# Two transformer layers with quantized gated FFN and mixture of experts

A Trainium2 kernel in raw Bass, and a series of changes to it. Each change is traced through the code, then its result is given.

The kernel runs eight sequences of 512 tokens through two layers on one core: attention and a quantized gated FFN, then attention and nine experts. A prologue, the "ahead" part, prepares the first sequence; seven looped turns then overlap layer 1 of one sequence with layer 0 of the next, and one last turn finishes the eighth sequence. For each layer the sync engine stores the split q and k to `scratch` and `rest`, and loads them back as the row stacks `qs[l]` and `ks[l]`, next to rows that hold the score maxima and rows that GPSIMD's `set_ones` filled. The tensor engine writes PSUM banks handed round by the `ring`, `mxs` and `accs` counters, and the scalar and vector engines read them out. Ordering between engines is by explicit semaphores, whose wait values in the turns are computed from the turn number.

## The inputs

The reference program's inputs, by name, type and shape:

~~~text
L0_attn_x: float32 [8, 512, 128]
L0_attn_w_qkv: float32 [128, 384]
L0_attn_w_out: float32 [128, 128]
L0_attn_b_out: float32 [128]
L0_ffn_w_gate: float32 [352, 128]
L0_ffn_w_up: float32 [352, 128]
L0_ffn_w_down: float32 [128, 352]
L1_attn_Wq: float32 [128, 128]
L1_attn_bq: float32 [128]
L1_attn_Wk: float32 [128, 128]
L1_attn_bk: float32 [128]
L1_attn_Wv: float32 [128, 128]
L1_attn_bv: float32 [128]
L1_attn_Wo: float32 [128, 128]
L1_attn_bo: float32 [128]
L1_ffn_Wr1: float32 [128, 32]
L1_ffn_br1: float32 [32]
L1_ffn_Wr2: float32 [32, 8]
L1_ffn_br2: float32 [8]
L1_ffn_Ws1: float32 [128, 512]
L1_ffn_bs1: float32 [512]
L1_ffn_Ws2: float32 [512, 128]
L1_ffn_bs2: float32 [128]
L1_ffn_We1: float32 [8, 128, 512]
L1_ffn_be1: float32 [8, 512]
L1_ffn_We2: float32 [8, 512, 128]
L1_ffn_be2: float32 [8, 128]
~~~

## The kernel

This version passes the check below. Parts that the changes do not touch are left out, as marked.

~~~python
import concourse.bass as bass
from concourse import mybir
from concourse.alu_op_type import AluOpType as ALU
from contextlib import ExitStack
FP32 = mybir.dt.float32
BF16 = mybir.dt.bfloat16
I32 = mybir.dt.int32
U32 = mybir.dt.uint32
ACT = mybir.ActivationFunctionType
AX = mybir.AxisListType
P = 128
B, T = 8, 512
NT = T // P
NH, HD = 16, 8
NP = 3
NQK = NP * NP - 1
HALF = NQK * HD
VW = HD + 1
HG = 4
NG = NH // HG
NB = NG // 2
F0 = 352
FC = [(0, 128), (128, 128), (256, 96)]
QB = 16
NE, FE = 9, 512
EC = FE // P
EPS = 1e-5
SCALE = 1.0 / float(HD) ** 0.5
NRING, NACC, NMX = 2, 2, 2
NEX = 3
NPAIR = NH * NT // 2
SLOTS = NG * NT
LEAD = 3
XT_SLOT, QK_SLOT, HT_SLOT = 6, 8, 12
# ... lines 35 to 39 left out
TWO_ONES = 1.0 + 127 * 2.0 ** -16
def head(g, j):
    return (g // 2 * HG + j) * 2 + g % 2
def main_rows(u):
    return slice(u * HALF, u * HALF + HALF)
def rest_rows(u):
    return slice(HALF - HD, HALF) if u else slice(HALF, HALF + HD)
def max_row(u, a):
    return HALF - HD - 2 + a if u else HALF + HD + a
def score_rows(u):
    return slice(0, P) if u else slice(0, HALF + HD + 2)
class Ring:
    def __init__(self, banks, ahead, turn, last):
        self.banks = banks
        self.uses = {"ahead": ahead, "turn": turn, "last": last}
        self.index = {part: {name: n for n, name in enumerate(names)} for part, names in self.uses.items()}
    def count(self, part, bank, until=None):
        n = len(self.uses[part]) if until is None else until
        return len(range(bank, n, self.banks))
    def at(self, part, it, name):
        n = self.index[part][name]
        bank = n % self.banks
        before = self.count(part, bank, n)
        if part != "ahead":
            before = it * self.count("turn", bank) + (self.count("ahead", bank) + before)
        return bank, before
    def start(self, part, it, bank):
        return 0 if part == "ahead" else it * self.count("turn", bank) + self.count("ahead", bank)
# ... lines 68 to 79 left out
    def ffn_up(t):
        return [("gate", t), ("up", t)]
    def attention_out(l, after_sums=(), after_oT=(), after_aT=()):
        return [*after_sums, *[("oT", l, t) for t in range(0, NT, 2)], *after_oT, ("aT", l), *after_aT, ("out", l)]
    def turn(last):
        r = [] if last else ["xT0", "q0", "k0"]
        r += ["hT0", "hT1", "hT2", "down"]
        if last:
            r += attention_out(0) + ["xT1"]
        else:
            r += attention_out(0, ["xqT", "v0"], ffn_up(0), ffn_up(1)) + ffn_up(2) + ffn_up(3) + ["xT1"]
        r += ["v1", "q1", "k1", "r1", ("H", 0, 0), "lg"]
        for e in range(NE):
            if e == 3:
                r += ["wT"]
            for c in range(EC):
                if (e, c) == M1_CHUNK:
                    r += ["m1"]
                if (e, c) != (0, 0):
                    r += [("H", e, c)]
        for k in range(SLOTS):
            if k == M0_SLOT and not last:
                r += ["m0"]
            r += [] if last else [("T", *tile) for tile in maxima_of_slot(k)]
        return r + attention_out(1)
    def lead():
        return [("E", 0, k, i) for k in range(LEAD) for i in range(HG // 2)]
# ... lines 107 to 124 left out
def two_layers(nc, x, w_qkv, w_out0, b_out0, w_gate, w_up, w_down, wqT, wkT, wvT, woT, bq, bk, bv, bo,
# ... lines 126 to 128 left out
    with ctx:
        def sb(name, shape, dt=FP32):
            return ctx.enter_context(nc.sbuf_tensor(name, shape, dt))
        def sem(name):
            return ctx.enter_context(nc.semaphore(name))
# ... lines 134 to 175 left out
        NQ = T // QB
# ... lines 177 to 184 left out
        rb = [ctx.enter_context(nc.psum_tensor(f"ring{i}", [P, 512], FP32)) for i in range(NRING)]
        acc = [ctx.enter_context(nc.psum_tensor(f"sums{i}", [P, 512], FP32)) for i in range(NACC)]
        mx = [ctx.enter_context(nc.psum_tensor(f"mx{i}", [P, 2, 512], FP32)) for i in range(NMX)]
# ... lines 188 to 194 left out
        consts_set, vec_set = sem("consts_set"), sem("vec_set")
        fp4_done, ones_set = sem("fp4_done"), sem("ones_set")
        x_in, x_used = sem("x_in"), sem("x_used")
        var_ready = [sem("var_ready0"), sem("var_ready1")]
# ... lines 199 to 202 left out
        scratch_out = sem("scratch_out")
        stack_in = [[sem(f"stack_in{l}_{hp}") for hp in range(NH // 2)] for l in range(2)]
        rest_in = [sem("rest_in0"), sem("rest_in1")]
        nm_row_in = [sem("nm_row_in0"), sem("nm_row_in1")]
        low_rows_in = sem("low_rows_in")
        pv_done = sem("pv_done")
        xq_ready, h_ready = sem("xq_ready"), sem("h_ready")
        lgd_ready, le_ready, gd_ready, e2_ready = sem("lgd_ready"), sem("le_ready"), sem("gd_ready"), sem("e2_ready")
        w9_ready = sem("w9_ready")
        mb_done, o_done = sem("mb_done"), sem("o_done")
        macc_free = sem("macc_free")
        N_WEIGHT_DMAS, N_FP4_DMAS, N_STORES, N_STACK, N_ROWS = 17, 7, 16 * 8, 16 * 4, 16 * 4
        def wait(eng, s, value):
            if type(value) is not int or value > 0:
                eng.wait_ge(s, value)
        def nth(l, b):
            if l == 0:
                return b * 2 if type(b) is not int or b > 0 else 1
            return b * 2 + 3 if type(b) is not int else b * 2 + 2
        def read_out(eng, part, it, name):
            bank, before = ring.at(part, it, name)
            eng.wait_ge(ring_free[bank], before + 1)
        def pair_read_out(eng, part, it, name):
            bank, before = mxs.at(part, it, name)
            eng.wait_ge(mx_free[bank], before + 1)
        def sums_read_out(eng, part, it, name):
            bank, before = accs.at(part, it, name)
            eng.wait_ge(acc_free[bank], before + 2)
        def slots_before(l, b):
            return b * (2 * SLOTS) + l * SLOTS
        def ex_buffer(l, k):
            return (2 + k + (1 - l) * SLOTS) % NEX
        block = ctx.enter_context(nc.Block())
        x_rows, out_rows = x.rearrange("b t c -> (b t) c"), out.rearrange("b t c -> (b t) c")
        @block.sync
        def _(sp):
            for dst, src in [(x_sb[:, :, :], None), (wqkv_sb[:, :], w_qkv), (wo_sb[0][:, :], w_out0), (wo_sb[1][:, :], woT),
# ... lines 240 to 246 left out
                             (b1_sb[:, :], b1), (b2_sb[:, :], b2)]:
                if src is None:
                    sp.dma_start(dst, x[0].rearrange("(t p) c -> p t c", p=P)).then_inc(x_in, 16)
                elif src is w_qkv:
                    sp.dma_start(dst, src).then_inc(qkv0_in, 16)
                else:
                    sp.dma_start(dst, src).then_inc(weights_in, 16)
            registers = []
            def fixed(value):
                if type(value) is int:
                    return value
                register = sp.alloc_register(f"fixed{len(registers)}")
                registers.append(register)
                sp.reg_mov(register, value)
                return sp.snap(register)
            def x_values(b):
                return fixed(b), fixed(b * T)
            def load_x(values):
                used, row = values
                sp.wait_ge(x_used, used)
                sp.wait_ge(xn_ready[0], used)
                sp.dma_start(x_sb[:, :, :], x_rows[bass.ds(row, T), :].rearrange("(t p) c -> p t c", p=P)).then_inc(x_in, 16)
            def stack_values(l, b):
                return fixed(nth(l, b)), fixed(nth(l, b) * N_STORES)
            def store_parts(l, values):
                split, stored = values
                sp.wait_ge(qk_split, split)
                sp.wait_ge(p3_ready, split)
                by_row = scratch[l].rearrange("m h (d n) t -> m (h d) n t", n=NQK)
                last_row = rest[l].rearrange("m h d t -> m (h d) t")
                for i in range(NP):
                    n = slice(NP * i, min(NP * i + NP, NQK))
                    width = n.stop - n.start
                    sp.dma_start(by_row[0, :, n, :], parts[:, i:i + 1, 0, :].broadcast_to([P, width, T])).then_inc(scratch_out, 16)
                    sp.dma_start(by_row[1, :, n, :], parts[:, 0:width, 1, :]).then_inc(scratch_out, 16)
                for m in range(2):
                    sp.dma_start(last_row[m], parts[:, NP - 1, m, :]).then_inc(scratch_out, 16)
                sp.wait_ge(scratch_out, stored)
            def load_stacks(l, first, last):
                for h in range(first, last):
                    for m, dst in ((1, ks[l]), (0, qs[l])):
                        sp.dma_start(dst[main_rows(h % 2), h, :], scratch[l, m, h]).then_inc(stack_in[l][h // 2], 16)
                for m, dst in ((1, ks[l]), (0, qs[l])):
                    for u in range(2):
                        heads = slice(first + u, last, 2)
                        sp.dma_start(dst[rest_rows(u), heads, :], rest[l, m, heads].rearrange("h d t -> d h t")).then_inc(rest_in[l], 16)
            def read_out_values(part, it, name):
                bank, before = ring.at(part, it, name)
                return ring_free[bank], fixed(before + 1)
            def load_max_rows(l, values):
                sp.wait_ge(*values)
                max_rows_of(l, 0, NH, nm_row_in[l])
            def max_rows_of(l, first, last, done):
                for a in range(2):
                    for u in range(2):
                        r = max_row(u, a)
                        sp.dma_start(qs[l][r:r + 1, first + u:last:2, :], nm_hl[u:last - first:2, a, :]).then_inc(done, 16)
            def turn(it, part):
                last = part == "last"
                if not last:
                    next_x, stacks0 = x_values(it + 1), stack_values(0, it + 1)
                    rows0 = read_out_values(part, it, "m0")
                    half_done, all_done = fixed(slots_before(0, it) + SLOTS // 2), fixed(slots_before(1, it))
                stacks1, rows1 = stack_values(1, it), read_out_values(part, it, "m1")
                if not last:
                    load_x(next_x)
                    store_parts(0, stacks0)
                    sp.wait_ge(pv_done, half_done)
                    load_stacks(0, 0, NH // 2)
                    sp.wait_ge(pv_done, all_done)
                    load_stacks(0, NH // 2, NH)
                store_parts(1, stacks1)
                load_stacks(1, 0, NH)
                load_max_rows(1, rows1)
                if not last:
                    load_max_rows(0, rows0)
            sp.wait_ge(ones_set, 4)
            store_parts(0, stack_values(0, 0))
            load_stacks(0, 0, NH // 2)
            load_stacks(0, NH // 2, NH)
            sp.dma_start(w1_sb[:, :, :], w1).then_inc(weights_in, 16)
            sp.dma_start(w2_sb[:, :, :, :], w2).then_inc(weights_in, 16)
            sp.wait_ge(ones_set, 8)
            for name, first, done in (("m0_low", 0, low_rows_in), ("m0_high", NH // 2, nm_row_in[0])):
                sp.wait_ge(*read_out_values("ahead", 0, name))
                max_rows_of(0, first, first + NH // 2, done)
            with sp.Fori(0, B - 1) as it:
                turn(it, "turn")
            turn(B - 1, "last")
        @block.gpsimd
        def _(pool):
            pool.memset(work[:, :], 0.0).then_inc(consts_set, 1)
            pool.memset(ident[:, :], 0.0).then_inc(consts_set, 1)
            pool.dma_start(bo_sb[1][:, :], bo.partition_broadcast(P)).then_inc(macc_free, 16)
            pool.wait_ge(consts_set, 2)
            pool.affine_select(out=ident[:, :], in_=ident[:, :], compare_op=ALU.not_equal, fill=1.0,
                               base=0, pattern=[[-1, P]], channel_multiplier=1).then_inc(consts_set, 1)
            pool.iota(iota8[:, :], pattern=[[1, 8]], base=0, channel_multiplier=0,
                      allow_small_or_imprecise_dtypes=True).then_inc(consts_set, 1)
            pool.memset(minus_half[:, :], -0.5).then_inc(consts_set, 1)
            pool.wait_ge(consts_set, 5)
            def rstd_of(l, b):
                pool.wait_ge(var_ready[l], b + 1)
                pool.tensor_tensor(rstd[:, :], veps[:, :], minus_half[:, :], ALU.pow).then_inc(rstd_ready[l], 1)
            def residual0(b):
                for t in range(NT):
                    last = pool.tensor_tensor(acc0[:, t, :], x_sb[:, t, :], bo_sb[0][:, :], ALU.add)
                last.then_inc(x_used, 1)
            def residual1(b):
                pool.wait_ge(macc_free, b * 16 + 16)
                for t in range(NT):
                    last = pool.tensor_tensor(macc[:, t, :], x1[:, t, :], bo_sb[1][:, :], ALU.add)
                last.then_inc(res_ready, 1)
            def third_part(l, b):
                pool.wait_ge(qk_split, nth(l, b))
                for m in range(2):
                    last = pool.tensor_tensor(parts[:, 2, m, :], qk_f[:, m, :], parts[:, 1, m, :], ALU.subtract)
                last.then_inc(p3_ready, 1)
            def store_out(part, it):
                read_out(pool, part, it, ("out", 1))
                pool.dma_start(out_rows[bass.ds(it * T, T), :].rearrange("(t p) c -> p t c", p=P), macc[:, :, :]).then_inc(macc_free, 16)
            def set_ones(l):
                for n, (rows, first, value) in enumerate([(qs[l][0:HALF], 1, 0.0), (ks[l][0:32], 1, 0.0),
                                                          (ks[l][32:HALF], 1, TWO_ONES), (ks[l][HALF:HALF + 32], 0, TWO_ONES)]):
                    pool.memset(rows[:, first:NH:2, :].bitcast(FP32), value).then_inc(ones_set, 1)
                    pool.wait_ge(ones_set, l * 4 + n + 1)
            rstd_of(0, 0)
            pool.wait_ge(rstd_ready[0], 1)
            set_ones(0)
            third_part(0, 0)
            pool.wait_ge(p3_ready, 1)
            set_ones(1)
            pool.wait_ge(weights_in, 16 * N_WEIGHT_DMAS)
            residual0(0)
            with pool.Fori(0, B - 1) as it:
                rstd_of(0, it + 1)
                third_part(0, it + 1)
                rstd_of(1, it)
                residual0(it + 1)
                residual1(it)
                third_part(1, it)
                store_out("turn", it)
            rstd_of(1, B - 1)
            residual1(B - 1)
            third_part(1, B - 1)
            store_out("last", B - 1)
            pool.wait_ge(macc_free, 16 * B + 16)
        @block.scalar
        def _(act):
            def from_ring(part, it, name):
                bank, before = ring.at(part, it, name)
                act.wait_ge(ring_full[bank], before + 1)
                return rb[bank], ring_free[bank]
            def copy_out(part, it, name, dst, rows=P, width=T):
                bank, free = from_ring(part, it, name)
                act.copy(dst, bank[0:rows, 0:width]).then_inc(free, 1)
            def values0(part, it):
                bank, free = from_ring(part, it, "v0")
                if part != "ahead":
                    act.wait_ge(pv_done, slots_before(1, it))
                act.copy(vs[0][:, :, :, VW:VW + HD].rearrange("p t h d -> p (t h) d"),
                         bank[:, :].rearrange("p (n d) -> p n d", d=HD)).then_inc(free, 1)
            def gates(part, it, t):
                bank, free = from_ring(part, it, ("gate", t))
                if t >= 2:
                    read_out(act, part, it, ("up", t - 2))
                act.activation(sg[:, t % 2, :], bank[:, 0:F0], ACT.Silu).then_inc(free, 1)
            def qk_out(l, part, it, b):
                wait(act, p3_ready, nth(l, b) - 1)
                for m, name in ((0, f"q{l}"), (1, f"k{l}")):
                    bank, free = from_ring(part, it, name)
                    if l == 0:
                        act.copy(qk_f[:, m, :], bank[:, :]).then_inc(free, 1)
                    else:
                        act.activation(qk_f[:, m, :], bank[:, :], ACT.Identity, bias=bqk_sb[:, m:m + 1]).then_inc(free, 1)
            def ffn_hidden(part, it, chunks):
                for c in chunks:
                    n = FC[c][1]
                    copy_out(part, it, f"hT{c}", hqT[0:n, c, :], rows=n)
            def buffer_free(l, b, k):
                if type(b) is not int or slots_before(l, b) + k >= NEX:
                    act.wait_ge(pv_done, slots_before(l, b) + (k - (NEX - 1)))
            def exponentials(l, part, it, b, k):
                if l == 1 and k == 1:
                    act.wait_ge(o_done, it * NE + NE)
                elif l == 0 or k >= NEX:
                    buffer_free(l, b, k)
                for i in range(HG // 2):
                    bank, before = mxs.at(part, it, ("E", l, k, i))
                    act.wait_ge(mx_full[bank], before + 1)
                    act.activation(ex[:, ex_buffer(l, k), 2 * i:2 * i + 2, :], mx[bank][:, :, :], ACT.Exp, scale=SCALE).then_inc(mx_free[bank], 1)
            def turn(it, part):
                last = part == "last"
                for k in range(LEAD, SLOTS):
                    if k == XT_SLOT + 1 and not last:
                        copy_out(part, it, "xT0", xnT[0][:, :])
                    if k == QK_SLOT + 1 and not last:
                        qk_out(0, part, it, it + 1)
                    if k == HT_SLOT + 1:
                        ffn_hidden(part, it, (0, 1))
                    if k == HT_SLOT + 3:
                        ffn_hidden(part, it, (2,))
                    exponentials(0, part, it, it, k)
                if last:
                    copy_out(part, it, ("aT", 0), attT[:, :])
                    copy_out(part, it, "xT1", xnT[1][:, :])
                else:
                    copy_out(part, it, "xqT", xqT[:, :])
                    values0(part, it)
                    gates(part, it, 0)
                    copy_out(part, it, ("aT", 0), attT[:, :])
                    gates(part, it, 1)
                    gates(part, it, 2)
                    gates(part, it, 3)
                    copy_out(part, it, "xT1", xnT[1][:, :])
                qk_out(1, part, it, it)
                bank, free = from_ring(part, it, "r1")
                act.activation(r1_sb[:, :], bank[0:32, :], ACT.Relu, bias=br1_sb[:, 0:1]).then_inc(free, 1)
                for e in range(NE):
                    if e == 0:
                        act.wait_ge(pv_done, slots_before(1, it))
                    if e == 3:
                        copy_out(part, it, "wT", w9T[:, :], rows=NE)
                    if e >= 2:
                        act.wait_ge(o_done, it * NE + (e - 1))
                    for c in range(EC):
                        bank, free = from_ring(part, it, ("H", e, c))
                        act.activation(ex[:, e % 2, c, :], bank[:, :], ACT.Silu, bias=b1_sb[:, e * EC + c:e * EC + c + 1]).then_inc(free, 1)
                    if e == 0:
                        act.wait_ge(lgd_ready, it + 1)
                        act.activation(le[:, :, :], le[:, :, :], ACT.Exp).then_inc(le_ready, 1)
                    if e == 1:
                        act.wait_ge(gd_ready, it + 1)
                        act.activation(e2[:, :], e2[:, :], ACT.Tanh, scale=0.25).then_inc(e2_ready, 1)
                for k in range(SLOTS):
                    exponentials(1, part, it, it, k)
                if not last:
                    exponentials(0, part, it, it + 1, 0)
                    exponentials(0, part, it, it + 1, 1)
                copy_out(part, it, ("aT", 1), attT[:, :])
                if not last:
                    exponentials(0, part, it, it + 1, 2)
            act.wait_ge(consts_set, 1)
            for a, w in ((0, w_gate), (3, w_up)):
                for c, (f, n) in enumerate(FC):
                    act.dma_start(work[0:n, (a + c) * P:(a + c + 1) * P], w[f:f + n, :]).then_inc(fp4_in, 16)
            act.dma_start(work[:, 6 * P:6 * P + F0], w_down).then_inc(fp4_in, 16)
            copy_out("ahead", 0, "xT0", xnT[0][:, :])
            qk_out(0, "ahead", 0, 0)
            values0("ahead", 0)
            for name, dst in (("wg", wgT), ("wu", wuT)):
                copy_out("ahead", 0, name, dst[:, :], width=F0)
            bank, free = from_ring("ahead", 0, "wd")
            act.copy(wdT[:, 0:2, :], bank[:, 0:2 * P].rearrange("p (c n) -> p c n", c=2))
            act.copy(wdT[0:FC[2][1], 2, :], bank[0:FC[2][1], 2 * P:3 * P]).then_inc(free, 1)
            copy_out("ahead", 0, "xqT", xqT[:, :])
            for t in range(NT):
                gates("ahead", 0, t)
            for k in range(LEAD):
                exponentials(0, "ahead", 0, 0, k)
            act.wait_ge(weights_in, 16 * N_WEIGHT_DMAS)
            with act.Fori(0, B - 1) as it:
                turn(it, "turn")
            turn(B - 1, "last")
        @block.vector
        def _(dve):
            def from_ring(part, it, name):
                bank, before = ring.at(part, it, name)
                dve.wait_ge(ring_full[bank], before + 1)
                return rb[bank], ring_free[bank]
            def norm_stats(l, b):
                src = x_sb if l == 0 else x1
                if l == 0:
                    dve.wait_ge(x_in, b * 16 + 16)
                for t in range(NT):
                    dve.bn_stats(stats[:, t, :], src[:, t, :])
                dve.drain()
                for t in range(NT):
                    dve.bn_aggr(mv[:, t, :], stats[:, t, :])
                dve.drain()
                dve.tensor_scalar(veps[:, :], mv[:, :, 1], EPS, None, ALU.add).then_inc(var_ready[l], 1)
            def norm_apply(l, b):
                src = x_sb if l == 0 else x1
                dve.wait_ge(rstd_ready[l], b + 1)
                for t in range(NT):
# ... lines 532 to 550 left out
                def each(a):
                    return a[:, 0:nb].unsqueeze(2).broadcast_to([P, nb, QB])
# ... lines 553 to 571 left out
            def quantize_x(b):
                dve.drain()
                quantize(xq[:, :, :].rearrange("p t c -> p (t c)"), xn[0][:, :, :].rearrange("p t c -> p (t c)"), T).then_inc(xq_ready, 1)
            def ffn_up(part, it, t):
                read_out(dve, part, it, ("gate", t))
                bank, free = from_ring(part, it, ("up", t))
                dve.tensor_tensor(h_sb[:, t, :], sg[:, t % 2, :], bank[:, 0:F0], ALU.mult).then_inc(free, 1)
# ... lines 579 to 588 left out
            def tile_maxima(part, it, h, t):
                bank, free = from_ring(part, it, ("T", h, t))
                dve.tensor_reduce(nm[0][:, t, h:h + 1], bank[:, :], AX.X, ALU.max, negate=True).then_inc(free, 1)
            def max_rows(l, part, it, b):
# ... lines 593 to 596 left out
                split_rows(part, it, f"m{l}", NH)
            def split_rows(part, it, name, rows):
                bank, free = from_ring(part, it, name)
                dve.tensor_copy(nm_hl[0:rows, 0, :], bank[0:rows, :])
                dve.drain()
                dve.tensor_tensor(nm_hl[0:rows, 1, :], bank[0:rows, :], nm_hl[0:rows, 0, :], ALU.subtract).then_inc(free, 1)
            def sums_out(l, part, it, n):
                dve.wait_ge(pv_done, slots_before(l, it) + (n + 1) * (2 * NT))
                bank = accs.at(part, it, ("pv", l, n))[0]
                dve.tensor_copy(pv_sb[:, n, :], acc[bank][:, :]).then_inc(acc_free[bank], 1)
# ... lines 607 to 664 left out
                def hidden(t):
                    quantize(h_sb[:, t, :], h_sb[:, t, :], F0).then_inc(h_ready, 1)
# ... lines 667 to 732 left out
            def quantize_weights(n):
                start, width = n * 3 * P, min(3 * P, 6 * P + F0 - n * 3 * P)
                quantize(work[:, start:start + width], work[:, start:start + width], width).then_inc(fp4_done, 1)
# ... lines 736 to 746 left out
            dve.wait_ge(consts_set, 5)
            quantize_weights(0)
            split_qk(0, "ahead", 0, 0)
            quantize_weights(1)
            quantize_weights(2)
            quantize_x(0)
            for pair in range(2):
                maxima(0, "ahead", 0, pair)
            for t in range(NT):
                ffn_up("ahead", 0, t)
                maxima(0, "ahead", 0, t + 2)
            for pair in range(NT + 2, NPAIR):
                if pair == NPAIR // 2 + 2:
                    split_rows("ahead", 0, "m0_low", NH // 2)
                maxima(0, "ahead", 0, pair)
            dve.wait_ge(low_rows_in, N_ROWS)
            split_rows("ahead", 0, "m0_high", NH // 2)
            dve.wait_ge(weights_in, 16 * N_WEIGHT_DMAS)
            with dve.Fori(0, B - 1) as it:
                turn("turn", it)
            turn("last", B - 1)
        @block.tensor
        def _(pe):
            def to_ring(part, it, name):
                bank, before = ring.at(part, it, name)
                wait(pe, ring_free[bank], before)
                return rb[bank], ring_full[bank]
            def transpose_tiles(part, it, name, src, cols=P):
                bank, full = to_ring(part, it, name)
                for t in range(NT):
                    last = pe.transpose(bank[0:cols, t * P:(t + 1) * P], src(t), ident[:, :])
                last.then_inc(full, 1)
            def product(part, it, name, lhsT, rhs, rows=P, width=T):
                bank, full = to_ring(part, it, name)
                pe.matmul(bank[0:rows, 0:width], lhsT, rhs, start=True, stop=True).then_inc(full, 1)
            def token_product(part, it, name, src, w, width=P):
                bank, full = to_ring(part, it, name)
# ... lines 784 to 786 left out
            def norm0(part, it, b):
                pe.wait_ge(xn_ready[0], b + 1)
                transpose_tiles(part, it, "xT0", lambda t: xn[0][:, t, :])
            def qk0(part, it):
                read_out(pe, part, it, "xT0")
                product(part, it, "q0", wqkv_sb[:, 0:P], xnT[0][:, :])
                product(part, it, "k0", wqkv_sb[:, P:2 * P], xnT[0][:, :])
            def v0(part, it):
                token_product(part, it, "v0", xnT[0], wqkv_sb[:, 2 * P:3 * P])
            def quantized_x(part, it, b):
                pe.wait_ge(xq_ready, b + 1)
                transpose_tiles(part, it, "xqT", lambda t: xq[:, t, :])
            def gate(part, it, t):
                if t == 0:
                    read_out(pe, part, it, "xqT")
                product(part, it, ("gate", t), xqT[:, t * P:(t + 1) * P], wgT[:, :], width=F0)
            def up(part, it, t):
                product(part, it, ("up", t), xqT[:, t * P:(t + 1) * P], wuT[:, :], width=F0)
            def ffn_up(part, it, t):
                gate(part, it, t)
                up(part, it, t)
# ... lines 808 to 820 left out
            def to_pair(part, it, name):
                bank, before = mxs.at(part, it, name)
                wait(pe, mx_free[bank], before)
                return mx[bank], mx_full[bank]
            def maxima(l, part, it, b, pair):
                hp, t = pair // NT, pair % NT
                if t == 0:
                    pe.wait_ge(stack_in[l][hp], (b + 1) * N_STACK)
                bank, full = to_pair(part, it, ("M", l, pair))
                products(l, bank[:, 0, :], 2 * hp, t)
                products(l, bank[:, 1, :], 2 * hp + 1, t).then_inc(full, 1)
            def products(l, bank, h, t):
                r = main_rows(h % 2)
                return pe.matmul(bank, qs[l][r, h, t * P:(t + 1) * P], ks[l][r, h, :], start=True, stop=True)
            def tile_maxima(part, it, h, t):
                if (h % 2, t) == (0, 0):
                    pe.wait_ge(stack_in[0][h // 2], (it + 2) * N_STACK)
                bank, full = to_ring(part, it, ("T", h, t))
                products(0, bank[:, :], h, t).then_inc(full, 1)
            def max_rows(l, part, it):
# ... lines 841 to 846 left out
                transpose_tiles(part, it, f"m{l}", lambda t: nm[l][:, t, :], cols=NH)
            def first_max_rows(name, first, last_pair):
                for pair in (last_pair - 1, last_pair):
                    pair_read_out(pe, "ahead", 0, ("M", 0, pair))
                transpose_tiles("ahead", 0, name, lambda t: nm[0][:, t, first:first + NH // 2], cols=NH // 2)
            def to_sums(part, it, name):
                bank, before = accs.at(part, it, name)
                pe.wait_ge(acc_free[bank], before + 1)
            def weighted_sums(l, part, it, k):
                g, s = k // NT, k % NT
                n, q = g // 2, g % 2
                if q == 0 and s == 0:
                    to_sums(part, it, ("pv", l, n))
                bank = accs.at(part, it, ("pv", l, n))[0]
                if l == 1 or k >= LEAD:
                    pair_read_out(pe, part, it, ("E", l, k, HG // 2 - 1))
                else:
                    pe.wait_ge(mx_free[NMX - 1], mxs.start(part, it, NMX - 1) + (k + 1 - LEAD))
                values = vs[l][:, :, :, :].rearrange("p t h c -> p (t h c)")
                for j in range(HG):
                    start = (s * NH + head(g, j)) * (2 * VW) + (1 - q) * VW
                    last = pe.matmul(acc[bank][32 * j:32 * j + 2 * VW, :], values[:, start:start + 2 * VW], ex[:, ex_buffer(l, k), j, :],
                                     start=q == 0 and s == 0, stop=q == 1 and s == NT - 1, tile_position=(0, 32 * j))
                last.then_inc(pv_done, 1)
# ... lines 871 to 878 left out
            def slot_scores(l, part, it, k):
                for i in range(HG // 2):
                    score_pair(l, part, it, k, i)
# ... lines 882 to 906 left out
            def expert_hidden(part, it, e, c):
                product(part, it, ("H", e, c), w1_sb[:, e, c * P:(c + 1) * P], xnT[1][:, :])
            def expert_out(part, it, e, t):
                if t == 0:
                    to_sums(part, it, ("o", e))
                    read_out(pe, part, it, ("H", e, EC - 1))
                bank = accs.at(part, it, ("o", e))[0]
                for c in range(EC):
                    last = pe.matmul(acc[bank][:, t * P:(t + 1) * P], ex[:, e % 2, c, t * P:(t + 1) * P], w2_sb[:, e, c, :],
                                     start=c == 0, stop=c == EC - 1)
                if t == NT - 1:
                    last.then_inc(o_done, 1)
            def turn(part, it):
# ... lines 920 to 937 left out
                if last_turn:
                    attention_out(0, part, it)
                else:
                    attention_out(0, part, it, [lambda: quantized_x(part, it, it + 1), lambda: v0(part, it)],
                                  [lambda: ffn_up(part, it, 0)],
# ... lines 943 to 948 left out
                transpose_tiles(part, it, "xT1", lambda t: xn[1][:, t, :])
                for pair in [] if last_turn else range(NT - 1, M0_IN_PROJECTION):
                    maxima(0, part, it, it + 1, pair)
                read_out(pe, part, it, "xT1")
                token_product(part, it, "v1", xnT[1], wv1_sb[:, :])
                product(part, it, "q1", wq1_sb[:, :], xnT[1][:, :])
                product(part, it, "k1", wk1_sb[:, :], xnT[1][:, :])
                product(part, it, "r1", wr1_sb[:, :], xnT[1][:, :], rows=32)
                expert_hidden(part, it, 0, 0)
                read_out(pe, part, it, "r1")
                token_product(part, it, "lg", r1_sb, wr2_sb[:, :], width=8)
                for e in range(NE):
                    if e == 3:
                        pe.wait_ge(w9_ready, it + 1)
                        transpose_tiles(part, it, "wT", lambda t: w9[:, t, :], cols=NE)
                    for c in range(EC):
                        if (e, c) == M1_CHUNK:
                            max_rows(1, part, it)
                        pairs = [(l, pair) for l, pair in maxima_of_chunk(e, c) if l == 1 or not last_turn]
                        for l, pair in pairs[:len(pairs) // 2]:
                            maxima(l, part, it, it if l else it + 1, pair)
                        if (e, c) != (0, 0):
                            expert_hidden(part, it, e, c)
                        for l, pair in pairs[len(pairs) // 2:]:
                            maxima(l, part, it, it if l else it + 1, pair)
                        if (e, c) == (3, 0):
                            output_biases(part, it)
                        if e >= 1:
                            expert_out(part, it, e - 1, c)
                for t in range(NT // 2):
                    expert_out(part, it, NE - 1, t)
                pe.wait_ge(rest_in[1], (it + 1) * N_STACK)
                pe.wait_ge(nm_row_in[1], it * N_ROWS + N_ROWS)
                slot_scores(1, part, it, 0)
                for t in range(NT // 2, NT):
                    expert_out(part, it, NE - 1, t)
                for k in range(SLOTS):
                    if k == M0_SLOT and not last_turn:
                        max_rows(0, part, it)
                    if k >= 1:
                        slot_scores(1, part, it, k)
                    if not last_turn:
                        for tile in maxima_of_slot(k):
                            tile_maxima(part, it, *tile)
                    if k >= 1:
                        weighted_sums(1, part, it, k - 1)
                if not last_turn:
                    pe.wait_ge(rest_in[0], (it + 2) * (2 * N_STACK))
                    pe.wait_ge(nm_row_in[0], it * N_ROWS + 2 * N_ROWS)
                    slot_scores(0, part, it, 0)
                weighted_sums(1, part, it, SLOTS - 1)
                if last_turn:
                    attention_out(1, part, it)
                else:
                    attention_out(1, part, it, [lambda: score_pair(0, part, it, 1, 0)],
                                  [lambda: score_pair(0, part, it, 1, 1)], [lambda: score_pair(0, part, it, 2, 0)])
                    score_pair(0, part, it, 2, 1)
            pe.wait_ge(consts_set, 5)
            pe.wait_ge(qkv0_in, 16)
            norm0("ahead", 0, 0)
            qk0("ahead", 0)
            v0("ahead", 0)
            pe.wait_ge(vec_set, 1)
            for n, (name, a) in enumerate((("wg", 0), ("wu", 3))):
                pe.wait_ge(fp4_done, n + 1)
                bank, full = to_ring("ahead", 0, name)
                for c, (f, n) in enumerate(FC):
                    last = pe.transpose(bank[:, f:f + n], work[0:n, (a + c) * P:(a + c + 1) * P], ident[0:n, 0:n])
                last.then_inc(full, 1)
            pe.wait_ge(fp4_done, 3)
            bank, full = to_ring("ahead", 0, "wd")
            for c, (f, n) in enumerate(FC):
                last = pe.transpose(bank[0:n, c * P:(c + 1) * P], work[:, 6 * P + f:6 * P + f + n], ident[:, :])
            last.then_inc(full, 1)
            quantized_x("ahead", 0, 0)
            for pair in range(2):
                maxima(0, "ahead", 0, 0, pair)
            read_out(pe, "ahead", 0, "wd")
            for t in range(NT):
                ffn_up("ahead", 0, t)
                maxima(0, "ahead", 0, 0, t + 2)
            for pair in range(NT + 2, NPAIR):
                if pair == NPAIR // 2 + 1:
                    first_max_rows("m0_low", 0, NPAIR // 2 - 1)
                maxima(0, "ahead", 0, 0, pair)
            first_max_rows("m0_high", NH // 2, NPAIR - 1)
            pe.wait_ge(rest_in[0], 2 * N_STACK)
            pe.wait_ge(low_rows_in, N_ROWS)
            for k in range(LEAD):
                slot_scores(0, "ahead", 0, k)
            pe.wait_ge(weights_in, 16 * N_WEIGHT_DMAS)
            with pe.Fori(0, B - 1) as it:
                turn("turn", it)
            turn("last", B - 1)
def kernel(**inputs):
    import numpy as np
    import concourse.bacc as bacc
    from concourse.bass_utils import run_bass_kernel_spmd
    def a(name):
        return np.asarray(inputs[name])
    arrays = {
        "x": a("L0_attn_x"),
        "w_qkv": a("L0_attn_w_qkv"), "w_out0": a("L0_attn_w_out"), "b_out0": a("L0_attn_b_out"),
        "w_gate": a("L0_ffn_w_gate"), "w_up": a("L0_ffn_w_up"), "w_down": a("L0_ffn_w_down"),
        "wqT": a("L1_attn_Wq").T, "wkT": a("L1_attn_Wk").T, "wvT": a("L1_attn_Wv").T, "woT": a("L1_attn_Wo").T,
        "bq": a("L1_attn_bq"), "bk": a("L1_attn_bk"), "bv": a("L1_attn_bv"), "bo": a("L1_attn_bo"),
        "wr1": a("L1_ffn_Wr1"), "br1": a("L1_ffn_br1"), "wr2": a("L1_ffn_Wr2"), "br2": a("L1_ffn_br2"),
        "w1": np.concatenate([a("L1_ffn_Ws1")[None], a("L1_ffn_We1")]).transpose(1, 0, 2),
        "b1": np.concatenate([a("L1_ffn_bs1")[None], a("L1_ffn_be1")]).reshape(NE * EC, P).T,
        "w2": np.concatenate([a("L1_ffn_Ws2")[None], a("L1_ffn_We2")]).reshape(NE, EC, P, P).transpose(2, 0, 1, 3),
        "b2": np.concatenate([a("L1_ffn_bs2")[None], a("L1_ffn_be2")]),
    }
    arrays = {name: np.ascontiguousarray(v) for name, v in arrays.items()}
    nc = bacc.Bacc("TRN2", target_bir_lowering=False, num_devices=1)
    args = {name: nc.dram_tensor(name, v.shape, FP32, kind="ExternalInput").ap() for name, v in arrays.items()}
    scratch = nc.dram_tensor("scratch", (2, 2, NH, HALF, T), BF16, kind="Internal").ap()
    rest = nc.dram_tensor("rest", (2, 2, NH, HD, T), BF16, kind="Internal").ap()
    out = nc.dram_tensor("out", (B, T, P), FP32, kind="ExternalOutput").ap()
    two_layers(nc, **args, scratch=scratch, rest=rest, out=out)
    r = run_bass_kernel_spmd(nc, [arrays], core_ids=[0])
    return r.results[0]["out"]
~~~

## The check

Each version is built for the chip and then run in the instruction-level simulator with its race detector on. The run must end, and the outputs must be finite and agree with the reference within bounds. A version can fail by a data race (a PSUM bank conflict among them), a semaphore race, a deadlock, NaN or inf, wrong values, a read of memory that it has not written, or a refusal by the build. The simulator fills memory that was never written with NaN and refuses most reads of bytes that still belong to an earlier tile.

## Change 1, to the kernel above

~~~diff
--- before.py
+++ after.py
@@ -977,7 +977,6 @@
                             expert_out(part, it, e - 1, c)
                 for t in range(NT // 2):
                     expert_out(part, it, NE - 1, t)
-                pe.wait_ge(rest_in[1], (it + 1) * N_STACK)
                 pe.wait_ge(nm_row_in[1], it * N_ROWS + N_ROWS)
                 slot_scores(1, part, it, 0)
                 for t in range(NT // 2, NT):
@@ -993,7 +992,6 @@
                     if k >= 1:
                         weighted_sums(1, part, it, k - 1)
                 if not last_turn:
-                    pe.wait_ge(rest_in[0], (it + 2) * (2 * N_STACK))
                     pe.wait_ge(nm_row_in[0], it * N_ROWS + 2 * N_ROWS)
                     slot_scores(0, part, it, 0)
                 weighted_sums(1, part, it, SLOTS - 1)
~~~

The change removes the tensor engine's waits on rest_in[1] and rest_in[0] in the turns, leaving only the nm_row_in waits directly in front of slot_scores(1, part, it, 0) and slot_scores(0, part, it, 0). Two things are to be checked: whether every rest_rows DMA into qs[1] and ks[1] has landed before slot_scores(1, part, it, 0) reads them, and whether the same holds for qs[0] and ks[0] before slot_scores(0, part, it, 0).

`load_stacks(1, 0, NH)` issues four DMAs into `rest_rows`, rows 64:72 for even heads and 56:64 for odd heads. Each carries `.then_inc(rest_in[l], 16)`: 64 per turn, 512 over eight turns. `score_rows` contains both ranges. The wait left on the tensor engine counts `nm_row_in[1]`, which the DMAs of `max_rows_of` raise, and `stack_in[1]` counts only the `main_rows` DMAs.

The max-row DMAs are issued later from the same sync queue. All 512 counts of `rest_in[1]` are left without a waiter.

For layer 0, `load_stacks` runs twice per sequence, 128 counts. The prologue keeps `pe.wait_ge(rest_in[0], 2 * N_STACK)`, which is 128 and covers the first sequence. Seven turns then raise the semaphore to 1024, with no wait above 128. The program ends with the increments of `rest_in[0]` past 128 and all those of `rest_in[1]` never waited for: a semaphore race.

Verdict: it fails with a semaphore race.

Result: the version failed with a semaphore race.

~~~text
SemaphoreRace: The program ends on core 0 but no engine of the core is ordered after these semaphore increments. Wait for each on core 0 before the program ends (a plain Pool drain also waits for Pool's own DMAs):
  semaphore $145 rest_in0: SP (I-230) (incremented it to 144), SP (I-231) (incremented it to 160), SP (I-232) (incremented it to 176), 52 more, and last SP (I-254) (incremented it to 1024)
  semaphore $146 rest_in1: SP (I-298) (incremented it to 16), SP (I-299) (incremented it to 32), SP (I-300) (incremented it to 48), 28 more, and last SP (I-360) (incremented it to 512)
~~~

## Change 2, to the kernel above

~~~diff
--- before.py
+++ after.py
@@ -218,7 +218,7 @@
         def nth(l, b):
             if l == 0:
                 return b * 2 if type(b) is not int or b > 0 else 1
-            return b * 2 + 3 if type(b) is not int else b * 2 + 2
+            return b * 2 + 2 if type(b) is int and b == B - 1 else b * 2 + 3
         def read_out(eng, part, it, name):
             bank, before = ring.at(part, it, name)
             eng.wait_ge(ring_free[bank], before + 1)
@@ -320,13 +320,13 @@
                 load_max_rows(1, rows1)
                 if not last:
                     load_max_rows(0, rows0)
-            sp.wait_ge(ones_set, 4)
+            sp.wait_ge(ones_set, 1)
             store_parts(0, stack_values(0, 0))
             load_stacks(0, 0, NH // 2)
             load_stacks(0, NH // 2, NH)
             sp.dma_start(w1_sb[:, :, :], w1).then_inc(weights_in, 16)
             sp.dma_start(w2_sb[:, :, :, :], w2).then_inc(weights_in, 16)
-            sp.wait_ge(ones_set, 8)
+            sp.wait_ge(ones_set, 2)
             for name, first, done in (("m0_low", 0, low_rows_in), ("m0_high", NH // 2, nm_row_in[0])):
                 sp.wait_ge(*read_out_values("ahead", 0, name))
                 max_rows_of(0, first, first + NH // 2, done)
@@ -378,7 +378,7 @@
             set_ones(1)
             pool.wait_ge(weights_in, 16 * N_WEIGHT_DMAS)
             residual0(0)
-            with pool.Fori(0, B - 1) as it:
+            for it in range(B - 1):
                 rstd_of(0, it + 1)
                 third_part(0, it + 1)
                 rstd_of(1, it)
@@ -505,7 +505,7 @@
             for k in range(LEAD):
                 exponentials(0, "ahead", 0, 0, k)
             act.wait_ge(weights_in, 16 * N_WEIGHT_DMAS)
-            with act.Fori(0, B - 1) as it:
+            for it in range(B - 1):
                 turn(it, "turn")
             turn(B - 1, "last")
         @block.vector
@@ -762,7 +762,7 @@
             dve.wait_ge(low_rows_in, N_ROWS)
             split_rows("ahead", 0, "m0_high", NH // 2)
             dve.wait_ge(weights_in, 16 * N_WEIGHT_DMAS)
-            with dve.Fori(0, B - 1) as it:
+            for it in range(B - 1):
                 turn("turn", it)
             turn("last", B - 1)
         @block.tensor
@@ -1037,7 +1037,7 @@
             for k in range(LEAD):
                 slot_scores(0, "ahead", 0, k)
             pe.wait_ge(weights_in, 16 * N_WEIGHT_DMAS)
-            with pe.Fori(0, B - 1) as it:
+            for it in range(B - 1):
                 turn("turn", it)
             turn("last", B - 1)
 def kernel(**inputs):
~~~

The change lowers the sync engine's ones_set waits to 1 and 2, unrolls the loops of the other four engines in Python, and rewrites nth for integer b. Two things are to be checked: whether nth(1, b) matches the counts of qk_split and p3_ready in every unrolled turn, and whether all set_ones memsets of qs[l] and ks[l] finish before load_stacks and max_rows_of write there.

`third_part` raises `p3_ready` once per call, in Pool's order: (0, 0), then (0, it + 1) and (1, it) in seven turns, then (1, 7). Call (1, it) is therefore number 2 * it + 3, from 3 to 15, and the last is number 16. `nth(1, b)` returns `b * 2 + 3` for integers 0 to 6 and 16 for `B - 1`. The sync engine's loop variable takes the same `b * 2 + 3`. `third_part` and `store_parts` both wait for `qk_split` at that same number, so the engines agree in every turn. `buffer_free` also tests the type of `b`; with an integer it skips its wait only where `slots_before(l, b) + k` is below `NEX`, which no call of a turn reaches.

`set_ones(0)` ends with Pool waiting for `ones_set` 4, and `third_part(0, 0)` is issued after that. `store_parts(0, ...)` waits for `p3_ready` 1 before any `load_stacks`, so all four memsets are complete although the wait in front asks for 1. `max_rows_of(0, ...)` follows in sync order and writes only `qs[0]`.

`set_ones(1)` ends with a wait for 8, above Pool's turns. `store_parts(1, ...)` of turn 0 needs `p3_ready` 3, raised behind that wait, so the layer 1 loads and max rows follow all eight memsets.

Verdict: it passes the check.

Result: the version passed the check.

## Change 3, on top of change 2

~~~diff
--- before.py
+++ after.py
@@ -320,17 +320,17 @@
                 load_max_rows(1, rows1)
                 if not last:
                     load_max_rows(0, rows0)
-            sp.wait_ge(ones_set, 1)
+            sp.wait_ge(ones_set, 4)
             store_parts(0, stack_values(0, 0))
             load_stacks(0, 0, NH // 2)
             load_stacks(0, NH // 2, NH)
             sp.dma_start(w1_sb[:, :, :], w1).then_inc(weights_in, 16)
             sp.dma_start(w2_sb[:, :, :, :], w2).then_inc(weights_in, 16)
-            sp.wait_ge(ones_set, 2)
+            sp.wait_ge(ones_set, 8)
             for name, first, done in (("m0_low", 0, low_rows_in), ("m0_high", NH // 2, nm_row_in[0])):
                 sp.wait_ge(*read_out_values("ahead", 0, name))
                 max_rows_of(0, first, first + NH // 2, done)
-            with sp.Fori(0, B - 1) as it:
+            for it in range(B - 1):
                 turn(it, "turn")
             turn(B - 1, "last")
         @block.gpsimd
~~~

The change raises the sync engine's ones_set waits to 4 and 8 and unrolls its loop in Python, so that fixed returns plain integers. Two things are to be checked: whether set_ones can bring ones_set to 4 and 8 without depending on work behind those waits, and whether the integer values from stack_values equal the counts that qk_split, p3_ready and scratch_out reach in each turn.

Pool enters `set_ones(0)` after `rstd_of(0, 0)`, which needs `var_ready[0]`. `norm_stats` raises it once `x_in` is 16, from a load that sync issues above its first wait. The four memsets then wait only on `ones_set` itself. For 8, Pool also needs `third_part(0, 0)`, that is `qk_split` at 1: `split_qk(0, "ahead", 0, 0)` stands before any `maxima`, and `qk0("ahead", 0)` uses `w_qkv`, also loaded above the wait. `set_ones(1)` precedes Pool's wait on `weights_in`, and `w1` and `w2` are issued above sync's wait for 8. No printed path leads back to either wait.

The prologue stores with `nth` 1. Turn `it` uses 2 * it + 2 for layer 0 and 2 * it + 3 for layer 1, and the last turn 16. Pool's `third_part` calls run in that order, one `p3_ready` each, behind `qk_split` at the same number. Each `store_parts` issues 6 + 2 DMAs of 16, which is `N_STORES` = 128, so `scratch_out` reaches 256 and 384 in turn 0 and 2048 at the end. Every call waits for its own total before the next stores start.

Verdict: it passes the check.

Result: the version passed the check.

## Change 4, on top of change 3

~~~diff
--- before.py
+++ after.py
@@ -330,7 +330,7 @@
             for name, first, done in (("m0_low", 0, low_rows_in), ("m0_high", NH // 2, nm_row_in[0])):
                 sp.wait_ge(*read_out_values("ahead", 0, name))
                 max_rows_of(0, first, first + NH // 2, done)
-            for it in range(B - 1):
+            with sp.Fori(0, B - 1) as it:
                 turn(it, "turn")
             turn(B - 1, "last")
         @block.gpsimd
~~~

The change puts the sync engine's turns back into sp.Fori, while the other four engines stay unrolled. Two things are to be checked: whether the registers made by fixed hold the current iteration's values for x_values, stack_values and read_out_values, and whether nth, given a loop variable, yields the same qk_split, p3_ready and scratch_out counts as the unrolled engines produce.

`turn(it, "turn")` is traced once, inside the body of `sp.Fori`, and calls `fixed` at its top, before `load_x`. For a value that is not an integer, `fixed` allocates a register of its own name, emits `sp.reg_mov(register, value)` and returns `sp.snap(register)`. These moves are part of the body, so they run again in every trip, and no other printed line rewrites the register within the trip. Trip `it` therefore has `it + 1` and `(it + 1) * T` for `load_x`, its own pair from each `stack_values`, and `before + 1` from `ring.at`, which is `it` times the bank's uses per turn plus a constant.

With the loop variable, `nth(0, it + 1)` is `b * 2`, giving 2, 4, up to 14, and `nth(1, it)` is `b * 2 + 3`, giving 3 to 15. The unrolled engines pass integers, 1 to 7 for layer 0 and 0 to 6 for layer 1, and reach the same two formulas; the last turn gives 16 on both sides. `p3_ready` rises once per `third_part` in this order, and `qk_split` is compared with the same numbers. `scratch_out` rises by 8 * 16 = 128 per `store_parts`, so `nth * N_STORES` is its total after each call.

Verdict: it passes the check.

Result: the version passed the check.

## Change 5, on top of change 3

~~~diff
--- before.py
+++ after.py
@@ -378,7 +378,7 @@
             set_ones(1)
             pool.wait_ge(weights_in, 16 * N_WEIGHT_DMAS)
             residual0(0)
-            for it in range(B - 1):
+            with pool.Fori(0, B - 1) as it:
                 rstd_of(0, it + 1)
                 third_part(0, it + 1)
                 rstd_of(1, it)
~~~

The change puts the GPSIMD engine's turns back into pool.Fori, while the other four engines stay unrolled. Two things are to be checked: whether third_part waits for the same qk_split count through nth with a loop variable as the unrolled split_qk reaches, and whether the ring_free and macc_free counts in store_out and residual1 keep macc correct in every iteration.

`third_part(0, it + 1)` with a loop variable waits for `qk_split` at `b * 2` = 2 * it + 2, and `third_part(1, it)` at 2 * it + 3. For integers `nth` has the same two formulas on these trips, so trip 0 waits for 2 and 3, trip 6 for 14 and 15, and the call after the loop for 16. The sync engine's unrolled `store_parts` compares `qk_split` and `p3_ready` with this same sequence, and `third_part` raises `p3_ready` once per call, in this order.

`macc_free` receives 16 from the `bo` load and 16 from each `store_out`. `residual1(b)` waits for `b * 16 + 16`: 16 at trip 0, when only the `bo` load counts, and then the load plus `b` finished stores. `residual1` thus overwrites `macc` only after the preceding store has completed, and two of these DMAs are never in flight together.

`store_out` waits through `read_out` for `before + 1` of `("out", 1)`, the final ring name of the turn. `ring.at` forms it as `it` times the bank's uses per turn plus constants, so each trip waits for its own read-out before storing rows from `it * T`. The closing wait, 16 * 8 + 16 = 144, covers every store.

Verdict: it passes the check.

Result: the version passed the check.
